# A change to a kernel

A Trainium2 kernel in raw Bass. Each change is traced through the code before it is run; then its result is given, and at the end why.

## The inputs

The reference program's inputs, by name, type and shape:

~~~text
L0_attn_x: float32 [4, 2048, 256]
L0_attn_Wq_down: float32 [256, 1024]
L0_attn_Wk_down: float32 [256, 1024]
L0_attn_Wv_down: float32 [256, 1024]
L0_attn_Wq_up_c: float32 [64, 8]
L0_attn_Wq_up_e: float32 [64, 8]
L0_attn_Wk_up_c: float32 [64, 8]
L0_attn_Wk_up_e: float32 [64, 8]
L0_attn_Wv_up: float32 [64, 16]
L0_attn_Wc: float32 [256, 256]
L0_ffn_W_fc: float32 [1024, 256]
L0_ffn_ln_w: float32 [1024]
L0_ffn_ln_b: float32 [1024]
L0_ffn_W_proj: float32 [256, 1024]
~~~

## The kernel

This version passes the check below. Parts that the changes do not touch are left out, as marked.

~~~python
import concourse.bass as bass
from concourse import mybir
from contextlib import ExitStack
fp32 = mybir.dt.float32
fp16 = mybir.dt.float16
bf16 = mybir.dt.bfloat16
ALU = mybir.AluOpType
ACT = mybir.ActivationFunctionType
AX = mybir.AxisListType
P = 128
B, T, C = 4, 2048, 256
H, L, DH = 16, 64, 16
HID = 1024
CC = C // P
HC = HID // P
CH = 512
NCH = B * T // CH
SUB = CH // P
TC = T // CH
G = 4
# ... lines 21 to 25 left out
LN_EPS = 1e-5
W_EPS = 1e-6
STRIP = 32
def grant(eng, *credits):
    for sem, value in credits:
        eng.nop().then_inc(sem, value)
class Steps:
    def __init__(self, eng, sem, per):
        self.eng, self.sem, self.per, self.n, self.base = eng, sem, per, 0, 0
    def start(self, turn):
        self.base, self.n = turn * self.per, 0
    def done(self, instruction):
        self.n += 1
        instruction.then_inc(self.sem, 1)
    def wait(self):
        self.eng.wait_ge(self.sem, self.base + self.n)
    def end(self):
        assert self.n == self.per, (self.n, self.per)
def wait_apart(eng, spare, sem, count, past, value):
    if not isinstance(count, int):
        count = eng.snap(count)
    eng.reg_mov(spare, count)
    eng.wait_ge(past, value)
    eng.wait_ge(sem, count)
def make_weights(nc, io, w):
# ... lines 51 to 134 stand in the diff
            pool.memset(idh[:, :], 0.0).then_inc(s_pool, 1)
            pool.wait_ge(s_pool, 2)
            for m in (w["ident"], idh):
                pool.affine_select(out=m[:, :], in_=m[:, :], compare_op=ALU.not_equal, fill=1.0, base=0,
                                   pattern=[[-1, P]], channel_multiplier=1).then_inc(s_const, 1)
            pool.memset(ones[:, :], 1.0).then_inc(s_const, 1)
            pool.memset(w["mhalf"][:, :], -0.5).then_inc(s_const, 1)
            pool.memset(w["strip"][:, :, :, :], 0.0).then_inc(s_pool, 1)
# ... lines 143 to 173 stand in the diff
                        dve.tensor_copy(upd[m][r, half, :], up[m][r, :]).then_inc(s_upd, 1)
                        continue
# ... lines 176 to 265 stand in the diff
                        pe.wait_ge(s_tpr, 4 * m + k - 1)
                    for a in range(2):
                        for cc in range(CC):
# ... lines 269 to 310 stand in the diff
            return ctx.enter_context(nc.sbuf_tensor(name, shape, dt))
        def sem(name):
# ... lines 313 to 320 stand in the diff
        rstd = sb("rstd", [P, SUB])
        nmr = sb("nmr", [P, SUB])
        part = [sb(f"part{i}", [P, PARTS, CH], fp16) for i in range(4)]
        rope = sb("rope", [P, CH])
        rot = sb("rot", [P, CH])
        Vs, R = w["Rt"]
        g = sb("g", [P, HC, 2, CH])
        gh = sb("gh", [P, HC, CH], fp16)
        gl = sb("gl", [P, HC, CH], fp16)
# ... lines 330 to 337 left out
        bank = [ctx.enter_context(nc.psum_tensor(f"bank{i}", [P, CH], fp32)) for i in range(8)]
        stats_ready = sem("stats_ready")
        rstd_ready = sem("rstd_ready")
        fvar_ready = sem("fvar_ready")
        frs_ready = sem("frs_ready")
        xn_ready = sem("xn_ready")
        xT_in_psum = sem("xT_in_psum")
        xT_ready = sem("xT_ready")
        xl_ready = sem("xl_ready")
# ... lines 347 to 350 left out
        part_stored = sem("part_stored")
        v_ready = sem("v_ready")
        v_read = sem("v_read")
        v_stored = w["v_stored"]
# ... lines 355 to 364 left out
        R_ready = sem("R_ready")
        R_stored = w["R_stored"]
        steps = sem("dve_steps")
        hidden_bank = [bank[i] for i in (6, 7)]
        strip_bank = bank[4]
        block = ctx.enter_context(nc.Block())
        x_v = io["x"].rearrange("(n s p) c -> n p s c", p=P, s=SUB)
        R_v = scr["R"].rearrange("(n s p) c -> n p s c", p=P, s=SUB)
        V_v = scr["V"].rearrange("n (t s p) c -> n t p s c", p=P, s=SUB)
        qk_v = [scr[m].rearrange("a b (h e) t -> a b h e t", e=DH) for m in ("Q", "K")]
# ... lines 375 to 381 stand in the diff
                if not isinstance(ch, int):
                    sp.dma_start(X[par][:, None, :, :], x_v[bass.ds(ch + 2, 1), :, :, :].rearrange("n p s c -> p n s c"))\
                        .then_inc(x_loaded[par], 16)
                b, t = ch // TC, ch % TC
                def store_part(m, tile):
                    if tile == 0:
                        sp.wait_ge(qk_read, ch * 4 + 2 * m + 1)
# ... lines 389 to 391 left out
                    for a in range(PARTS):
                        for p0, n, e0, ne in rows:
                            dst = qk_v[m][a, bass.ds(b, 1), :, e0:e0 + ne, bass.ds(t * CH, CH)]
                            sp.dma_start(dst, part[2 * m + tile][p0:p0 + n, a, :]).then_inc(part_stored, 16)
# ... lines 396 to 403 left out
                sp.dma_start(R_v[bass.ds(ch, 1), :, :, :].rearrange("n p s c -> p n s c"), R[:, None, :, :])\
                    .then_inc(R_stored, 16)
# ... lines 406 to 411 left out
            for k in range(2):
                sp.wait_ge(x_loaded[k], 16 * (NCH // 2))
            sp.wait_ge(part_stored, 16 + 16 * STORES * NCH)
        @block.gpsimd
        def _(pool):
            def rsqrt(out, in_):
                return pool.tensor_tensor(out=out[:, :], in0=in_[:, :], in1=w["mhalf"][:, :], op=ALU.pow)
            def add_constant(par, loaded):
                pool.wait_ge(x_loaded[par], loaded)
# ... lines 421 to 428 stand in the diff
                    pool.wait_ge(stats_ready, ch + 2)
                    rsqrt(rstd, ve).then_inc(rstd_ready, 1)
                pool.wait_ge(R_ready, ch + 1)
                if not last:
                    add_constant(1 - par, i2 * 16 + 16 + 16 * par)
                pool.wait_ge(fvar_ready, ch + 1)
                rsqrt(frs, fve).then_inc(frs_ready, 1)
# ... lines 436 to 441 left out
        def _(dve):
            me = Steps(dve, steps, 13)
            spare = dve.alloc_register("spare_of_dve")
            def stats(x, loaded, count):
                dve.wait_ge(loaded, count)
                for s in range(SUB):
                    i = dve.bn_stats(st6[:, s, :], x[:, s, :])
                me.done(i)
                wait_apart(dve, spare, steps, me.base + me.n, x_loaded[0], 16)
                for s in range(SUB):
                    i = dve.bn_aggr(mv[:, s, :], st6[:, s, :])
                me.done(i)
                me.wait()
                dve.tensor_scalar(ve[:, :], mv[:, :, 1], LN_EPS, None, ALU.add).then_inc(stats_ready, 1)
            def normalise(x, count):
                dve.wait_ge(rstd_ready, count)
                me.done(dve.scalar_tensor_tensor(out=nmr[:, :], in0=mv[:, :, 0], scalar=-1.0, in1=rstd[:, :],
                                                 op0=ALU.mult, op1=ALU.mult))
                me.wait()
                for s in range(SUB):
                    i = dve.tensor_scalar(xn[:, s, :], x[:, s, :], rstd[:, s:s + 1], nmr[:, s:s + 1],
                                          ALU.mult, ALU.add)
                i.then_inc(xn_ready, 1)
            def low_x(turn):
                for cc in range(CC):
                    dve.wait_ge(xT_ready, turn * CC + cc + 1)
                    dve.tensor_tensor(out=xl[:, cc, :], in0=bank[4 + cc][:, :], in1=xh[:, cc, :], op=ALU.subtract)\
                        .then_inc(xl_ready, 1)
            def low_g(ch, hc):
                dve.wait_ge(gh_ready, ch * HC + hc + 1)
                dve.scalar_tensor_tensor(out=gl[:, hc, :], in0=g[:, hc, 0, :], scalar=w["lnw"][:, hc:hc + 1],
                                         in1=gh[:, hc, :], op0=ALU.mult, op1=ALU.subtract).then_inc(gl_ready, 1)
# ... lines 474 to 478 left out
            def read_rotated(m, ch, t):
                src = bank[2 * m + 1]
# ... lines 481 to 483 left out
                for p0 in (0, 64):
                    i = dve.scalar_tensor_tensor(out=rot[64 - p0:128 - p0, :], in0=src[p0:p0 + 64, :],
                                                 scalar=w["qscale"][p0:p0 + 64, 0:1], in1=w["sin"][p0:p0 + 64, t],
                                                 op0=ALU.mult, op1=ALU.mult)
                i.then_inc(qk_read, 1)
            def split_rotated(m, ch):
                dst = part[2 * m + 1]
                dve.wait_ge(qk_read, ch * 4 + 2 * m + 2)
                me.done(dve.tensor_tensor(out=rope[:, :], in0=rope[:, :], in1=rot[:, :], op=ALU.add))
                me.wait()
                me.done(dve.tensor_copy(dst[:, 0, :], rope[:, :]))
                me.wait()
# ... lines 496 to 509 stand in the diff
                if not last:
                    stats(X[1 - par], x_loaded[1 - par], i2 * 16 + 16 + 16 * par)
                for hc in range(2, 5):
                    low_g(ch, hc)
                if not last:
                    dve.wait_ge(xT_in_psum, ch * 2 + 2)
                    normalise(X[1 - par], ch + 2)
# ... lines 517 to 532 left out
                    dve.scalar_tensor_tensor(out=ft[:, s, :], in0=w["NB"][:, :], scalar=fst[:, s, 0:1],
                                             in1=bank[s][:, 0:C], op0=ALU.mult, op1=ALU.add).then_inc(ffn_read, 1)
# ... lines 535 to 539 left out
                me.done(dve.tensor_scalar(frw[:, :], frs[:, :], w["wmax"][:, 0:1], None, ALU.mult))
# ... lines 541 to 556 left out
        def _(act):
            def xT_evac(turn):
                for cc in range(CC):
                    act.wait_ge(xT_in_psum, turn * 2 + cc + 1)
                    act.activation(xh[:, cc, :], bank[4 + cc][:, :], ACT.Copy).then_inc(xT_ready, 1)
            def high(m, ch):
                act.wait_ge(part_stored, ch * (16 * STORES) + 16)
                act.wait_ge(qk_ready, ch * 4 + 2 * m + 1)
                act.activation(part[2 * m][:, 0, :], bank[2 * m][:, :], ACT.Copy, scale=w["qscale"][:, 0:1]).then_inc(high_ready, 1)
# ... lines 566 to 572 stand in the diff
                        act.wait_ge(h_ready, ch * HC + hc + 1)
                        act.activation(g[:, hc, 0, :], hidden_bank[hc % 2][:, :], ACT.Gelu).then_inc(h_read, 1)
                    if hc:
                        act.wait_ge(h_read, ch * HC + hc + 2)
                        act.activation(gh[:, hc - 1, :], g[:, hc - 1, 0, :], ACT.Copy, scale=w["lnw"][:, hc - 1:hc])\
                            .then_inc(gh_ready, 1)
                        act.activation(g[:, hc - 1, 1, :], g[:, hc - 1, 0, :], ACT.Square).then_inc(g2_ready, 1)
                    if hc == 6:
                        high(0, ch)
                high(1, ch)
                act.wait_ge(v_stored, ch * (16 * QB) + 16)
                for k in range(2):
                    act.wait_ge(v_ready, ch * 2 + k + 1)
                    act.activation(Vs[:, 2 * k:2 * k + 2, :], hidden_bank[k][:, :].rearrange("p (s c) -> p s c", s=2),
                                   ACT.Copy, scale=w["pall"][:, 2:3]).then_inc(v_read, 1)
# ... lines 588 to 594 left out
        def _(pe):
            def transposes(turn):
                pe.wait_ge(xn_ready, turn + 1)
                for cc in range(CC):
                    for s in range(SUB):
                        i = pe.transpose(bank[4 + cc][:, s * P:(s + 1) * P], xn[:, s, cc * P:(cc + 1) * P], w["ident"][:, :])
                    i.then_inc(xT_in_psum, 1)
# ... lines 602 to 607 left out
            def sum_strips(ch):
                pe.wait_ge(g2_ready, ch * HC + HC)
# ... lines 610 to 615 left out
            def query_keys(ch, t, cc):
                if cc == 0:
                    pe.wait_ge(ffn_read, ch * 4 + t + 1)
                for k, (half, x) in enumerate((("WQKh", xh), ("WQKh", xl), ("WQKl", xh))):
                    i = pe.matmul(bank[t][:, :], lhsT=w[half][:, cc, t * P:(t + 1) * P], rhs=x[:, cc, :],
                                  start=cc + k == 0, stop=cc + k == CC + 1)
                if cc == CC - 1:
                    i.then_inc(qk_ready, 1)
            def hidden_means(s):
                pe.matmul(bank[s][:, C:C + 2], lhsT=strips[:, s * P:(s + 1) * P], rhs=w["mean_cols"][:, :], start=True, stop=True)\
# ... lines 626 to 632 stand in the diff
                    if hc >= HC // 2:
                        query_keys(ch, (hc - HC // 2) // 2, hc % 2)
                    pe.wait_ge(h_read, ch * HC + hc + 1)
                    for k, (cc, x) in enumerate(((0, xh), (1, xh), (0, xl), (1, xl))):
                        i = pe.matmul(hidden_bank[hc % 2][:, :], lhsT=w["WF"][:, cc, hc * P:(hc + 1) * P], rhs=x[:, cc, :],
                                      start=k == 0, stop=k == 3)
                    i.then_inc(h_ready, 1)
# ... lines 640 to 642 left out
                pe.wait_ge(h_read, (ch + 1) * HC + 2)
# ... lines 644 to 666 left out
ST, SM, PT = 2, 3, 8
# ... lines 668 to 707 left out
NE = len(SEQ)
# ... lines 709 to 724 left out
def score_units():
    units, steps = [], []
    for c in range(TC):
        wide = [j for j in range(SUB * c + 1)]
        for j in wide:
            first = len(units)
            units += [(c, ((hp, j, CH, 0),)) for hp in range(G // 2)]
            steps.append((c, ((j, CH, ((first, 0), (first + 1, 0))),)))
        d, first = SUB * c, len(units)
# ... lines 734 to 771 left out
TURNED, TURNED_BACK, LAST_OWN = NE + 1 + 4 * SUB, NE + 2 + 4 * SUB, NE + 3 + 4 * SUB
# ... lines 773 to 800 left out
def load_qk(sp, scr, quad, q, k, loaded):
    b, hq = quad // QB, quad % QB
    for name, dst, rows in (("Q", q, QROWS), ("K", k, KROWS)):
        for r, a in enumerate(rows):
            src = scr[name].rearrange("a b (q p g e) t -> a b q g e p t", p=G // 2, g=2, e=DH)[a]
# ... lines 806 to 811 left out
def attention(nc, io, w, scr):
    with ExitStack() as ctx:
        def sb(name, shape, dt=fp32):
            return ctx.enter_context(nc.sbuf_tensor(name, shape, dt))
        def sem(name):
            return ctx.enter_context(nc.semaphore(name))
        Q = [w["Q0"]] + [sb(f"Q{i}", [P, G // 2, T], fp16) for i in range(1, SLOTS)]
        K = [w["K0"]] + [sb(f"K{i}", [P, G // 2, T], fp16) for i in range(1, SLOTS)]
        Vr = sb("V_raw", [P, T // P, G * DH])
        V = [sb(f"V{i}", [P, T // P, G, 2 * DH]) for i in range(VSLOTS)]
# ... lines 822 to 824 left out
        ones = sb("ones_b", [P, CH], fp16)
# ... lines 826 to 845 left out
        sm = [ctx.enter_context(nc.psum_tensor(f"sm{i}", [P, CH], fp32)) for i in range(SM)]
# ... lines 847 to 908 left out
        def _(sp):
            def load_v(quad):
                src = scr["V"].rearrange("n (j p) d -> n p j d", p=P)
                src = src[quad] if isinstance(quad, int) else \
# ... lines 913 to 920 left out
            def load_kc(quad):
                b, hq = quad // QB, quad % QB
                sp.wait_ge(apart_steps, 5 * quad - 3) if quad else sp.wait_ge(kc_made, 1)
                for r, a in enumerate(KROWS):
                    src = scr["K"].rearrange("a b (q p g e) t -> a b q g e p t", p=G // 2, g=2, e=DH)[1 - a]
# ... lines 926 to 1083 left out
            def normalise(quad, half):
                pool.wait_ge(inverse_spread, 16 * G * (2 * quad + half + 1))
                y = Yc[quad // QB % 2][:, quad % QB // 2, WIDE * half:WIDE * (half + 1)]
                pool.tensor_tensor(out=y, in0=y, in1=spread[half][:, :], op=ALU.mult).then_inc(normed, 1)
# ... lines 1088 to 1171 left out
        def _(dve):
# ... lines 1173 to 1191 left out
            def add(quad, slot, e, g, s):
# ... lines 1193 to 1199 left out
            def take(quad, slot, e, last):
# ... lines 1201 to 1209 left out
                def best(h, t, k):
                    row = (h % 2) * (G // 2) + h // 2
# ... lines 1212 to 1266 left out
            turned = sm[(slot * NE + TURNED) % SM][:, :].rearrange("p (s h k) -> p s h k", s=SUB, h=G)
# ... lines 1268 to 1283 left out
        def _(pe):
# ... lines 1285 to 1295 left out
            half = {"last": 1}
            def both_halves():
                first = 1 - half["last"]
# ... lines 1299 to 1408 left out
def build(nc, io):
    scr = {
        "Q": nc.dram_tensor("scratch_q", (PARTS, B, H * DH, T), fp16).ap(),
        "K": nc.dram_tensor("scratch_k", (PARTS, B, H * DH, T), fp16).ap(),
        "V": nc.dram_tensor("scratch_v", (NQ, T, G * DH), fp32).ap(),
        "R": nc.dram_tensor("scratch_r", (B * T, C), fp32).ap(),
        "L": nc.dram_tensor("scratch_l", (2 * NQ, G, WIDE), fp32).ap(),
        "I": nc.dram_tensor("scratch_i", (2 * NQ, G, WIDE), fp32).ap(),
    }
    with ExitStack() as ctx:
        w = {"ident": ctx.enter_context(nc.sbuf_tensor("ident", [P, P], fp32)),
             "Q0": ctx.enter_context(nc.sbuf_tensor("Q0", [P, G // 2, T], fp16)),
             "K0": ctx.enter_context(nc.sbuf_tensor("K0", [P, G // 2, T], fp16)),
             "qk_loaded0": ctx.enter_context(nc.semaphore("qk_loaded0")),
             "Rt": [ctx.enter_context(nc.sbuf_tensor(f"Rt{i}", [P, SUB, C], fp32)) for i in range(2)],
             "v_stored": ctx.enter_context(nc.semaphore("v_stored")),
             "R_stored": ctx.enter_context(nc.semaphore("R_stored"))}
        with ExitStack() as early:
# ... lines 1427 to 1433 stand in the diff
            w["X"] = [early.enter_context(nc.sbuf_tensor(f"x{i}", [P, SUB, C], fp32)) for i in range(2)]
            w["x_loaded"] = [early.enter_context(nc.semaphore(f"x_loaded{i}")) for i in range(2)]
            make_weights(nc, io, w)
            project_and_feed_forward(nc, io, w, scr)
        attention(nc, io, w, scr)
_INS = {"x": "L0_attn_x", "Wq_down": "L0_attn_Wq_down", "Wk_down": "L0_attn_Wk_down", "Wv_down": "L0_attn_Wv_down",
        "Wq_up_c": "L0_attn_Wq_up_c", "Wq_up_e": "L0_attn_Wq_up_e", "Wk_up_c": "L0_attn_Wk_up_c",
        "Wk_up_e": "L0_attn_Wk_up_e", "Wv_up": "L0_attn_Wv_up", "Wc": "L0_attn_Wc", "W_fc": "L0_ffn_W_fc",
        "ln_w": "L0_ffn_ln_w", "ln_b": "L0_ffn_ln_b", "W_proj": "L0_ffn_W_proj"}
def _rope_tables():
    import numpy as np
    half = DH // 2
# ... lines 1446 to 1448 left out
    cos, sin = [f(emb)[:, dim].T.astype(np.float32) for f in (np.cos, np.sin)]
    return np.ascontiguousarray(cos), np.concatenate([sin[64:], -sin[:64]])
def kernel(**inputs):
# ... lines 1452 to 1456 left out
    arrays, io = {}, {}
    for short, name in _INS.items():
        arrays[f"in_{short}"] = _np.ascontiguousarray(inputs[name])
    shape = arrays["in_x"].shape
    arrays["in_x"] = arrays["in_x"].reshape(-1, shape[-1])
    arrays["in_cos"], arrays["in_sin"] = _rope_tables()
    for name, a in arrays.items():
        io[name[3:]] = nc.dram_tensor(name, a.shape, _mybir.dt.from_np(a.dtype), kind="ExternalInput").ap()
    io["out"] = nc.dram_tensor("out_0", arrays["in_x"].shape, _mybir.dt.float32, kind="ExternalOutput").ap()
# ... lines 1466 to 1468 left out
~~~

## The check

Each version is built for the chip and then run in the instruction-level simulator with its race detector on. The run must end, and the outputs must be finite and agree with the reference within bounds. A version can fail by a data race, a semaphore race, a deadlock, NaN or inf, wrong values, a read of memory that it has not written, or a refusal by the build. The simulator fills memory that was never written with NaN and refuses most reads of bytes that still belong to an earlier tile. The race detector takes semaphore waits and drains, with what follows from them, as order. Queue order serves between TensorE's matmuls and transposes, except in the row-tile case below; on another engine it does not order a compute instruction's write after an earlier compute instruction's read, whatever the distance. It also counts as data races, when nothing orders them, two engines on one PSUM bank and 32-partition quadrant, reads included; two matmuls from different row tiles of one tiling mode into one bank and quadrant; and two Pool instructions in which different Q7 cores both read or both write the same 16 partitions, the cores being counted from each operand's start partition. A wait on an engine's compute instruction covers its earlier compute instructions. Most reads of SBUF or PSUM bytes last written under another tensor's name are refused, padding included.

## Change 1, to the kernel above

~~~diff
--- before.py
+++ after.py
@@ -51,84 +51,116 @@
     with ExitStack() as ctx:
         def sb(name, shape, dt=fp32):
             return ctx.enter_context(nc.sbuf_tensor(name, shape, dt))
+        def ps(name, shape, dt=fp32):
+            return ctx.enter_context(nc.psum_tensor(name, shape, dt))
         def sem(name):
             return ctx.enter_context(nc.semaphore(name))
         down = [sb(f"w_down{m}", [P, CC, H * L]) for m in range(3)]
         downT = sb("w_downT", [P, H // 2, C])
         up = [sb(f"w_up{m}", [P, 16]) for m in range(3)]
         upd = [sb(f"w_upd{m}", [P, 2, DH]) for m in range(3)]
+        foldT = sb("w_foldT", [P, 2, C])
         fc = sb("w_fc_raw", [P, HC, C])
         pj = sb("w_proj_raw", [P, CC, HID])
+        pabs = sb("w_proj_abs", [P, CC, HID], fp16)
         fneg = sb("w_fneg", [P, HC, C], fp16)
         fter = sb("w_fter", [P, HC, C], fp16)
         pneg = sb("w_pneg", [P, CC, HID], fp16)
         pter = sb("w_pter", [P, CC, HID], fp16)
-        lnw = sb("w_lnw", [P, HC])
-        lnb = sb("w_lnb", [P, HC])
-        wb = sb("w_bias_rows", [P, HC, C])
-        ww = sb("w_scale_rows", [P, HC, C])
-        wrec = sb("w_wrec", [P, 1])
-        wmax = sb("w_wmax", [P, 1])
+        ln = sb("w_ln", [P, 2, HC])
+        lnn = sb("w_ln_normal", [P, 2, HC])
+        lns = sb("w_ln_split", [P, 2, HC, 2], fp16)
+        csum = sb("w_column_parts", [2, 2, C])
+        lmax = sb("w_ln_max", [P, 2])
+        lall = sb("w_ln_all", [P, 2])
+        lrec = sb("w_ln_rec", [P, 2])
+        lrow = sb("w_ln_row", [2, 1])
+        ldiag = sb("w_ln_diag", [2, 2])
         asum = sb("w_asum", [P, 2])
         thr = sb("w_thr", [P, 2])
         nthr = sb("w_nthr", [P, 2])
         ones = sb("w_ones", [P, P])
         pmax = sb("w_pmax", [P, 3])
+        prow = [sb(f"w_prow{i}", [2, 1]) for i in range(2)]
+        pdiag = [sb(f"w_pdiag{i}", [2, 2]) for i in range(2)]
         prec = sb("w_prec", [P, 3])
         qkrec = sb("w_qkrec", [P, 1])
         wqk = sb("w_qk_raw", [P, CC, 4 * P])
         wv = sb("w_v_raw", [P, CC, C])
         idh = sb("w_idh", [P, P], fp16)
-        tp = [ctx.enter_context(nc.psum_tensor(f"wp_t{i}", [P, CH], fp32)) for i in range(2)]
-        fo = [ctx.enter_context(nc.psum_tensor(f"wp_f{i}", [P, CH], fp32)) for i in range(2)]
-        th = [ctx.enter_context(nc.psum_tensor(f"wp_h{i}", [P, 1024], fp16)) for i in range(2)]
-        sm = ctx.enter_context(nc.psum_tensor("wp_s", [P, CH], fp32))
+        xn = sb("w_xn", [P, SUB, C])
+        st6 = sb("w_st6", [P, SUB, 6])
+        mv = sb("w_mv", [P, SUB, 2])
+        ve = sb("w_ve", [P, SUB])
+        rstd = sb("w_rstd", [P, SUB])
+        nmr = sb("w_nmr", [P, SUB])
+        xh, xl = w["xh"], w["xl"]
+        tp = [ps(f"wp_t{i}", [P, CH]) for i in range(2)]
+        fo = ps("wp_fo", [P, CH])
+        fq = ps("wp_fq", [P, CH])
+        th = [ps(f"wp_h{i}", [P, 1024], fp16) for i in range(2)]
+        sm = ps("wp_s", [P, CH])
+        xp = ps("wp_x", [P, CH])
         s_down = [sem(f"w_down_loaded{m}") for m in range(3)]
-        s_up = sem("w_up_loaded")
-        s_ff = sem("w_ff_loaded")
-        s_misc = sem("w_misc_loaded")
+        s_up = [sem(f"w_up_loaded{m}") for m in range(3)]
+        s_fc = sem("w_fc_loaded")
+        s_pj = sem("w_proj_loaded")
+        s_ln = sem("w_ln_loaded")
+        s_rope = sem("w_rope_loaded")
         s_const = sem("w_const_ready")
         s_pool = sem("w_pool_steps")
         s_dve = sem("w_dve_steps")
         s_upd = sem("w_upd_ready")
         s_asum = sem("w_asum_ready")
+        s_asump = sem("w_asum_proj_ready")
         s_sum = sem("w_sum_ready")
         s_ter = sem("w_ternary_ready")
         s_tp = sem("w_transposed")
         s_tpr = sem("w_transposed_read")
         s_fo = sem("w_folded")
         s_for = sem("w_folded_read")
+        s_fq = sem("w_folded_back")
+        s_fqr = sem("w_folded_back_read")
         s_th = sem("w_ternary_transposed")
         s_thr = sem("w_ternary_transposed_read")
+        s_lmax = sem("w_ln_max_rows")
+        s_lrow = sem("w_ln_max_row")
+        s_ldiag = sem("w_ln_max_diag")
+        s_lall = sem("w_ln_max_all")
+        s_split = sem("w_ln_split_ready")
         s_cs = sem("w_column_sums")
-        s_wmax = sem("w_wmax_rows")
-        s_wall = sem("w_wmax_all")
+        s_csr = sem("w_column_sums_read")
+        s_cb = sem("w_column_sums_all")
         s_pmax = sem("w_projection_max_rows")
+        s_prow = sem("w_projection_max_row")
+        s_pdiag = sem("w_projection_max_diag")
         s_pall = sem("w_projection_max_all")
         s_qkrec = sem("w_qk_reciprocal")
         s_qscale = sem("w_qk_scale")
+        s_stats = sem("w_stats_ready")
+        s_rstd = sem("w_rstd_ready")
+        s_xn = sem("w_xn_ready")
+        s_xT = sem("w_xT_in_psum")
+        s_xh = sem("w_xh_ready")
+        s_xl = sem("w_xl_ready")
         block = ctx.enter_context(nc.Block())
         ups = [("Wq_up_c", "Wq_up_e"), ("Wk_up_c", "Wk_up_e"), ("Wv_up",)]
+        UPD = (4, 8, 10)
         @block.sync
         def _(sp):
-            sp.dma_start(fc[:, :, :], io["W_fc"].rearrange("(p a) c -> p a c", a=HC)).then_inc(s_ff, 16)
-            sp.dma_start(pj[:, :, :], io["W_proj"].rearrange("(a p) h -> p a h", p=P)).then_inc(s_ff, 16)
-            for m, names in enumerate(ups):
-                for half in range(2):
-                    for k, name in enumerate(names):
-                        wide = io[name].shape[1]
-                        sp.dma_start(up[m][64 * half:64 * half + 64, k * wide:(k + 1) * wide],
-                                     io[name]).then_inc(s_up, 16)
-            for m, name in enumerate(("Wq_down", "Wk_down", "Wv_down")):
+            x_v = io["x"].rearrange("(n s p) c -> n p s c", p=P, s=SUB)
+            def load_down(m, name):
                 sp.dma_start(down[m][:, :, :], io[name].rearrange("(a p) n -> p a n", p=P)).then_inc(s_down[m], 16)
-            sp.dma_start(lnw[:, :], io["ln_w"].rearrange("(p a) -> p a", a=HC)).then_inc(s_misc, 16)
-            sp.dma_start(lnb[:, :], io["ln_b"].rearrange("(p a) -> p a", a=HC)).then_inc(s_misc, 16)
-            sp.dma_start(w["cos"][:, :], io["cos"]).then_inc(s_misc, 16)
-            sp.dma_start(w["sin"][:, :], io["sin"]).then_inc(s_misc, 16)
-            x_v = io["x"].rearrange("(n s p) c -> n p s c", p=P, s=SUB)
-            for k in range(2):
-                sp.dma_start(w["X"][k][:, :, :], x_v[k]).then_inc(w["x_loaded"][k], 16)
-            sp.wait_ge(s_misc, 64)
+            sp.dma_start(fc[:, :, :], io["W_fc"].rearrange("(p a) c -> p a c", a=HC)).then_inc(s_fc, 16)
+            load_down(0, "Wq_down")
+            sp.dma_start(pj[:, :, :], io["W_proj"].rearrange("(a p) h -> p a h", p=P)).then_inc(s_pj, 16)
+            load_down(1, "Wk_down")
+            sp.dma_start(w["X"][0][:, :, :], x_v[0]).then_inc(w["x_loaded"][0], 16)
+            load_down(2, "Wv_down")
+            sp.dma_start(w["cos"][:, :], io["cos"]).then_inc(s_rope, 16)
+            sp.dma_start(w["sin"][:, :], io["sin"]).then_inc(s_rope, 16)
+            sp.dma_start(w["X"][1][:, :, :], x_v[1]).then_inc(w["x_loaded"][1], 16)
+            sp.wait_ge(s_rope, 32)
         @block.gpsimd
         def _(pool):
             pool.memset(w["ident"][:, :], 0.0).then_inc(s_pool, 1)
@@ -143,31 +175,18 @@
             pool.wait_ge(s_pool, 3)
             for k in range(2):
                 pool.memset(w["strip"][:, k, :, k:k + 1], 1.0).then_inc(s_const, 1)
-            pool.wait_ge(s_wmax, 1)
-            pool.partition_all_reduce(w["wall"][:, :], wmax[:, :], P, bass.bass_isa.ReduceOp.max).then_inc(s_wall, 1)
-            pool.wait_ge(s_pmax, 3)
-            pool.partition_all_reduce(w["pall"][:, :], pmax[:, :], P, bass.bass_isa.ReduceOp.max).then_inc(s_pall, 1)
+            pool.wait_ge(s_const, 6)
+            pool.tensor_tensor(out=rstd[:, :], in0=ones[:, 0:SUB], in1=w["mhalf"][:, :], op=ALU.pow).then_inc(s_pool, 1)
+            pool.wait_ge(s_stats, 1)
+            pool.wait_ge(s_pool, 4)
+            pool.tensor_tensor(out=rstd[:, :], in0=ve[:, :], in1=w["mhalf"][:, :], op=ALU.pow).then_inc(s_rstd, 1)
             pool.wait_ge(s_qkrec, 1)
-            pool.wait_ge(s_const, 6)
             pool.tensor_tensor(out=w["qscale"][:, :], in0=qkrec[:, :], in1=w["mhalf"][:, 0:1], op=ALU.pow).then_inc(s_qscale, 1)
         @block.vector
         def _(dve):
             me = Steps(dve, s_dve, 0)
-            for m in range(3):
-                me.done(dve.memset(upd[m][:, :, :], 0.0))
-            dve.wait_ge(s_const, 2)
-            me.done(dve.tensor_reduce(out=w["mean_cols"][:, :], in_=w["ident"][:, :].rearrange("p (a k) -> p k a", k=2), axis=AX.X,
-                                      op=ALU.add))
-            me.wait()
-            me.done(dve.tensor_scalar(w["mean_cols"][:, :], w["mean_cols"][:, :], 2.0 / (STRIP * HID), None, ALU.mult))
-            dve.wait_ge(s_ff, 32)
-            dve.tensor_reduce(out=asum[:, 0:1], in_=fc[:, :, :], axis=AX.XY, op=ALU.add,
-                              apply_absolute_value=True).then_inc(s_asum, 1)
-            dve.tensor_reduce(out=asum[:, 1:2], in_=pj[:, :, :], axis=AX.XY, op=ALU.add,
-                              apply_absolute_value=True).then_inc(s_asum, 1)
-            dve.wait_ge(s_up, 16 * 10)
-            me.wait()
-            for m in range(3):
+            def spread_up(m):
+                dve.wait_ge(s_up[m], 16 * 2 * len(ups[m]))
                 for half in range(2):
                     r = slice(64 * half, 64 * half + 64)
                     if m == 2:
@@ -176,90 +195,188 @@
                     eo = up[m][r, 8:16].rearrange("p (d g) -> p g d", g=2)
                     dve.tensor_copy(upd[m][r, half, 0:8], up[m][r, 0:8]).then_inc(s_upd, 1)
                     dve.tensor_copy(upd[m][r, half, 8:16].rearrange("p (g d) -> p g d", g=2), eo).then_inc(s_upd, 1)
-            dve.wait_ge(s_sum, 1)
-            me.done(dve.tensor_scalar(thr[:, :], sm[:, 0:2], 0.5 / (HID * C), 0.5 * W_EPS, ALU.mult, ALU.add))
-            me.wait()
-            me.done(dve.tensor_scalar(nthr[:, :], thr[:, :], -1.0, None, ALU.mult))
-            me.wait()
-            for n, (raw, neg, ter) in enumerate(((fc, fneg, fter), (pj, pneg, pter))):
+            def threshold(n):
+                dve.wait_ge(s_sum, n + 1)
+                me.done(dve.tensor_scalar(thr[:, n:n + 1], sm[:, n:n + 1], 0.5 / (HID * C), 0.5 * W_EPS, ALU.mult, ALU.add))
+                me.wait()
+                me.done(dve.tensor_scalar(nthr[:, n:n + 1], thr[:, n:n + 1], -1.0, None, ALU.mult))
+                me.wait()
+            def ternary(n, raw, neg, ter):
                 flat = [t[:, :, :].rearrange("p a b -> p (a b)") for t in (raw, neg, ter)]
                 me.done(dve.tensor_scalar(flat[1], flat[0], nthr[:, n:n + 1], None, ALU.is_lt))
                 me.wait()
                 dve.scalar_tensor_tensor(out=flat[2], in0=flat[0], scalar=thr[:, n:n + 1], in1=flat[1],
                                          op0=ALU.is_gt, op1=ALU.subtract).then_inc(s_ter, 1)
-            dve.wait_ge(s_misc, 64)
-            dve.tensor_reduce(out=wmax[:, :], in_=lnw[:, :], axis=AX.X, op=ALU.max, apply_absolute_value=True)\
-                .then_inc(s_wmax, 1)
-            dve.wait_ge(s_wall, 1)
-            me.done(dve.tensor_scalar(w["wmax"][:, :], w["wall"][:, :], 1e-30, None, ALU.max))
+            def max_diagonal(k, turned, row, diag, ready):
+                me.done(dve.tensor_reduce(out=row[0:k, :], in_=turned, axis=AX.X, op=ALU.max))
+                me.wait()
+                dve.tensor_scalar(diag[0:k, 0:k], w["ident"][0:k, 0:k], row[0:k, 0:1], None, ALU.mult).then_inc(ready, 1)
+            def low_x(cc):
+                dve.wait_ge(s_xh, cc + 1)
+                dve.tensor_tensor(out=xl[:, cc, :], in0=xp[:, :], in1=xh[:, cc, :], op=ALU.subtract).then_inc(s_xl, 1)
+            for m in range(3):
+                me.done(dve.memset(upd[m][:, :, :], 0.0))
+            dve.wait_ge(s_const, 2)
+            me.done(dve.tensor_reduce(out=w["mean_cols"][:, :], in_=w["ident"][:, :].rearrange("p (a k) -> p k a", k=2), axis=AX.X,
+                                      op=ALU.add))
             me.wait()
-            me.done(dve.reciprocal(wrec[:, :], w["wmax"][:, :]))
+            me.done(dve.tensor_scalar(w["mean_cols"][:, :], w["mean_cols"][:, :], 2.0 / (STRIP * HID), None, ALU.mult))
             me.wait()
-            me.done(dve.tensor_scalar(w["lnw"][:, :], lnw[:, :], wrec[:, 0:1], None, ALU.mult))
+            dve.wait_ge(s_fc, 16)
+            dve.tensor_reduce(out=asum[:, 0:1], in_=fc[:, :, :], axis=AX.XY, op=ALU.add,
+                              apply_absolute_value=True).then_inc(s_asum, 1)
+            spread_up(0)
+            threshold(0)
+            ternary(0, fc, fneg, fter)
+            dve.wait_ge(s_ln, 32)
+            dve.tensor_reduce(out=lmax[:, :], in_=ln[:, :, :], axis=AX.X, op=ALU.max, apply_absolute_value=True)\
+                .then_inc(s_lmax, 1)
+            spread_up(1)
+            spread_up(2)
+            dve.wait_ge(w["x_loaded"][0], 16)
+            for s in range(SUB):
+                i = dve.bn_stats(st6[:, s, :], w["X"][0][:, s, :])
+            me.done(i)
             me.wait()
-            for n in range(2):
-                dve.wait_ge(s_th, n + 1)
-                dve.tensor_copy(w["WF"][:, n, :], th[n % 2][:, :]).then_inc(s_thr, 1)
-            for n in range(2):
-                dve.wait_ge(s_th, 3 + n)
-                for k in range(4):
-                    hc = 4 * n + k
-                    src = th[n % 2][:, k * C:(k + 1) * C]
-                    dve.tensor_copy(w["WP"][:, hc, :], src)
-                    dve.tensor_scalar(ww[:, hc, :], src, w["lnw"][:, hc:hc + 1], None, ALU.mult)
-                    i = dve.tensor_scalar(wb[:, hc, :], src, lnb[:, hc:hc + 1], None, ALU.mult)
-                i.then_inc(s_thr, 1)
-            dve.wait_ge(s_for, 6)
+            for s in range(SUB):
+                i = dve.bn_aggr(mv[:, s, :], st6[:, s, :])
+            me.done(i)
+            me.wait()
+            dve.tensor_scalar(ve[:, :], mv[:, :, 1], LN_EPS, None, ALU.add).then_inc(s_stats, 1)
+            threshold(1)
+            ternary(1, pj, pneg, pter)
+            dve.wait_ge(s_rstd, 1)
+            me.done(dve.scalar_tensor_tensor(out=nmr[:, :], in0=mv[:, :, 0], scalar=-1.0, in1=rstd[:, :],
+                                             op0=ALU.mult, op1=ALU.mult))
+            me.wait()
+            for s in range(SUB):
+                i = dve.tensor_scalar(xn[:, s, :], w["X"][0][:, s, :], rstd[:, s:s + 1], nmr[:, s:s + 1], ALU.mult, ALU.add)
+            i.then_inc(s_xn, 1)
+            dve.wait_ge(s_lrow, 1)
+            max_diagonal(2, sm[0:2, P:2 * P], lrow, ldiag, s_ldiag)
+            dve.wait_ge(s_lall, 1)
+            me.done(dve.tensor_scalar(lall[:, :], sm[:, 2:4], 1e-30, None, ALU.max))
+            me.wait()
+            dve.tensor_copy(w["wmax"][:, :], lall[:, 0:1])
+            me.done(dve.reciprocal(lrec[:, :], lall[:, :]))
+            me.wait()
+            for k in range(2):
+                me.done(dve.tensor_scalar(lnn[:, k, :], ln[:, k, :], lrec[:, k:k + 1], None, ALU.mult))
+            me.wait()
+            dve.tensor_copy(w["lnw"][:, :], lnn[:, 0, :])
+            me.done(dve.tensor_copy(lns[:, :, :, 0], lnn[:, :, :]))
+            me.wait()
+            dve.tensor_tensor(out=lns[:, :, :, 1], in0=lnn[:, :, :], in1=lns[:, :, :, 0], op=ALU.subtract).then_inc(s_split, 1)
             raws = [wqk[:, :, 0:2 * P], wqk[:, :, 2 * P:4 * P], wv[:, :, :]]
             highs = [w["WQKh"][:, :, 0:2 * P], w["WQKh"][:, :, 2 * P:4 * P], w["WVh"][:, :, :]]
             lows = [w["WQKl"][:, :, 0:2 * P], w["WQKl"][:, :, 2 * P:4 * P], w["WVl"][:, :, :]]
-            for m in range(3):
-                dve.tensor_reduce(out=pmax[:, m:m + 1], in_=raws[m], axis=AX.XY, op=ALU.max, apply_absolute_value=True).then_inc(s_pmax, 1)
-            dve.wait_ge(s_pall, 1)
-            me.done(dve.tensor_scalar(w["pall"][:, :], w["pall"][:, :], 1e-30, None, ALU.max))
-            me.wait()
-            me.done(dve.reciprocal(prec[:, :], w["pall"][:, :]))
-            me.wait()
+            def row_max(m):
+                dve.wait_ge(s_fqr, m + 1)
+                dve.tensor_reduce(out=pmax[:, m:m + 1], in_=raws[m], axis=AX.XY, op=ALU.max, apply_absolute_value=True)\
+                    .then_inc(s_pmax, 1)
+            def turned_max(i, m0, k):
+                dve.wait_ge(s_prow, i + 1)
+                max_diagonal(k, sm[0:k, (2 + i) * P:(3 + i) * P], prow[i], pdiag[i], s_pdiag)
+            def reciprocals(i, m0, k):
+                dve.wait_ge(s_pall, i + 1)
+                me.done(dve.tensor_scalar(w["pall"][:, m0:m0 + k], sm[:, 4 + m0:4 + m0 + k], 1e-30, None, ALU.max))
+                me.wait()
+                me.done(dve.reciprocal(prec[:, m0:m0 + k], w["pall"][:, m0:m0 + k]))
+                me.wait()
+            def split(ms):
+                for m in ms:
+                    me.done(dve.tensor_scalar(highs[m], raws[m], prec[:, m:m + 1], None, ALU.mult))
+                me.wait()
+                for m in ms:
+                    dve.scalar_tensor_tensor(out=lows[m], in0=raws[m], scalar=prec[:, m:m + 1], in1=highs[m],
+                                             op0=ALU.mult, op1=ALU.subtract)
+            row_max(0)
+            low_x(0)
+            row_max(1)
+            turned_max(0, 0, 2)
+            low_x(1)
+            reciprocals(0, 0, 2)
             dve.tensor_tensor(out=qkrec[:, :], in0=prec[:, 0:1], in1=prec[:, 1:2], op=ALU.mult).then_inc(s_qkrec, 1)
-            for m in range(3):
-                me.done(dve.tensor_scalar(highs[m], raws[m], prec[:, m:m + 1], None, ALU.mult))
-            me.wait()
-            for m in range(3):
-                dve.scalar_tensor_tensor(out=lows[m], in0=raws[m], scalar=prec[:, m:m + 1], in1=highs[m], op0=ALU.mult, op1=ALU.subtract)
+            split((0, 1))
+            row_max(2)
+            turned_max(1, 2, 1)
+            dve.wait_ge(s_cs, 1)
+            dve.tensor_copy(csum[:, :, :], tp[1][0:2, :].rearrange("p (k c) -> p k c", k=2)).then_inc(s_csr, 1)
+            reciprocals(1, 2, 1)
+            split((2,))
+            dve.wait_ge(s_cb, 1)
+            dve.tensor_scalar(w["NB"][:, :], tp[0][:, 0:C], -1.0, None, ALU.mult)
+            dve.tensor_scalar(w["CB"][:, :], tp[0][:, C:2 * C], lall[:, 1:2], None, ALU.mult)
             dve.wait_ge(s_qscale, 1)
-            dve.wait_ge(s_cs, 1)
-            dve.tensor_scalar(w["NB"][:, :], sm[:, 0:C], -1.0, None, ALU.mult)
-            dve.tensor_copy(w["CB"][:, :], sm[:, C:2 * C]).then_inc(s_cs, 1)
         @block.scalar
         def _(act):
-            for m in range(3):
+            def load_up(m):
+                for half in range(2):
+                    for k, name in enumerate(ups[m]):
+                        wide = io[name].shape[1]
+                        act.dma_start(up[m][64 * half:64 * half + 64, k * wide:(k + 1) * wide],
+                                      io[name]).then_inc(s_up[m], 16)
+            def turned_evac(m):
                 for k in range(4):
                     act.wait_ge(s_tp, 4 * m + k + 1)
                     if m and k == 0:
-                        act.wait_ge(s_fo, 2 * m)
+                        act.wait_ge(s_fo, m)
                     act.activation(downT[:, 2 * k:2 * k + 2, :],
                                    tp[k % 2][:, :].rearrange("p (a c) -> p a c", a=2), ACT.Copy).then_inc(s_tpr, 1)
+            def folded_evac(m):
+                act.wait_ge(s_fo, m + 1)
+                if m:
+                    act.wait_ge(s_fq, m)
+                act.activation(foldT[:, :, :], fo[:, :].rearrange("p (a c) -> p a c", a=2), ACT.Copy).then_inc(s_for, 1)
+            def weights_evac(m):
+                act.wait_ge(s_fq, m + 1)
+                if m == 2:
+                    act.activation(wv[:, :, :], fq[:, :].rearrange("p (a c) -> p a c", a=2), ACT.Copy).then_inc(s_fqr, 1)
+                    return
+                scale = float(DH) ** -0.5 if m == 0 else 1.0
+                base = m * 2 * P
                 for cc in range(CC):
-                    act.wait_ge(s_fo, 2 * m + cc + 1)
-                    if m == 2:
-                        act.activation(wv[:, cc, :], fo[cc][:, 0:C], ACT.Copy).then_inc(s_for, 1)
-                        continue
-                    scale = float(DH) ** -0.5 if m == 0 else 1.0
-                    base = m * 2 * P
-                    src = fo[cc][:, 0:H * DH].rearrange("p (h e) -> p h e", e=DH)
+                    src = fq[:, cc * C:(cc + 1) * C].rearrange("p (h e) -> p h e", e=DH)
                     act.activation(wqk[:, cc, base:base + P].rearrange("p (h e) -> p h e", e=8),
                                    src[:, :, 0:8], ACT.Copy, scale=scale)
                     for g in range(2):
                         i = act.activation(
                             wqk[:, cc, base + P + 64 * g:base + P + 64 * (g + 1)].rearrange("p (h d) -> p h d", d=4),
                             src[:, :, 8 + 4 * g:12 + 4 * g], ACT.Copy, scale=scale)
-                    i.then_inc(s_for, 1)
+                i.then_inc(s_fqr, 1)
+            def high_x(cc):
+                act.wait_ge(s_xT, cc + 1)
+                act.activation(xh[:, cc, :], xp[:, :], ACT.Copy).then_inc(s_xh, 1)
+            load_up(0)
+            act.dma_start(ln[:, 0, :], io["ln_w"].rearrange("(p a) -> p a", a=HC)).then_inc(s_ln, 16)
+            act.dma_start(ln[:, 1, :], io["ln_b"].rearrange("(p a) -> p a", a=HC)).then_inc(s_ln, 16)
+            load_up(1)
+            load_up(2)
+            turned_evac(0)
+            act.wait_ge(s_pj, 16)
+            act.activation(pabs[:, :, :], pj[:, :, :], ACT.Abs, accum_out=asum[:, 1:2]).then_inc(s_asump, 1)
+            folded_evac(0)
+            for n in range(2):
+                act.wait_ge(s_th, n + 1)
+                act.activation(w["WF"][:, n, :], th[n][:, :], ACT.Copy).then_inc(s_thr, 1)
+            weights_evac(0)
+            turned_evac(1)
+            high_x(0)
+            folded_evac(1)
+            weights_evac(1)
+            for n in range(2):
+                act.wait_ge(s_th, 3 + n)
+                act.activation(w["WP"][:, 4 * n:4 * n + 4, :], th[n][:, :].rearrange("p (a c) -> p a c", a=4), ACT.Copy)\
+                    .then_inc(s_thr, 1)
+            high_x(1)
+            turned_evac(2)
+            folded_evac(2)
+            weights_evac(2)
         @block.tensor
         def _(pe):
-            pe.wait_ge(s_const, 3)
-            pe.wait_ge(s_asum, 2)
-            pe.matmul(sm[:, 0:2], lhsT=ones[:, :], rhs=asum[:, :], start=True, stop=True).then_inc(s_sum, 1)
-            def fold(m):
+            def total(n):
+                pe.matmul(sm[:, n:n + 1], lhsT=ones[:, :], rhs=asum[:, n:n + 1], start=True, stop=True).then_inc(s_sum, 1)
+            def turn_down(m):
                 pe.wait_ge(s_down[m], 16)
                 for k in range(4):
                     if 4 * m + k >= 2:
@@ -269,42 +386,87 @@
                             i = pe.transpose(tp[k % 2][:, a * C + cc * P:a * C + (cc + 1) * P],
                                              down[m][:, cc, (2 * k + a) * P:(2 * k + a + 1) * P], w["ident"][:, :])
                     i.then_inc(s_tp, 1)
-                pe.wait_ge(s_tpr, 4 * m + 4)
-                if m == 0:
-                    pe.wait_ge(s_upd, 10)
+            def fold(m):
+                pe.wait_ge(s_upd, UPD[m])
+                if m:
+                    pe.wait_ge(s_for, m)
                 n = 2 * DH
+                for hp in range(H // 2):
+                    if hp % 2 == 0:
+                        pe.wait_ge(s_tpr, 4 * m + hp // 2 + 1)
+                    q = hp % 4
+                    i = pe.matmul(fo[n * q:n * (q + 1), (hp // 4) * C:(hp // 4 + 1) * C], lhsT=upd[m][:, :, :].rearrange("p a n -> p (a n)"),
+                                  rhs=downT[:, hp, :], start=True, stop=True, tile_position=(0, n * q))
+                i.then_inc(s_fo, 1)
+            def turn_back(m):
+                pe.wait_ge(s_for, m + 1)
+                if m:
+                    pe.wait_ge(s_fqr, m)
                 for cc in range(CC):
-                    if m:
-                        pe.wait_ge(s_for, 2 * (m - 1) + cc + 1)
-                    for hp in range(H // 2):
-                        i = pe.matmul(fo[cc][:, hp * n:(hp + 1) * n], lhsT=downT[:, hp, cc * P:(cc + 1) * P],
-                                      rhs=upd[m][:, :, :].rearrange("p a n -> p (a n)"), start=True, stop=True)
-                    i.then_inc(s_fo, 1)
+                    for j in range(2):
+                        i = pe.transpose(fq[:, cc * C + j * P:cc * C + (j + 1) * P], foldT[:, j, cc * P:(cc + 1) * P], w["ident"][:, :])
+                i.then_inc(s_fq, 1)
             def transpose_fc():
-                pe.wait_ge(s_ter, 2)
+                pe.wait_ge(s_ter, 1)
                 for cc in range(CC):
                     for hc in range(HC):
                         i = pe.transpose(th[cc][:, hc * P:(hc + 1) * P], fter[:, hc, cc * P:(cc + 1) * P], idh[:, :])
                     i.then_inc(s_th, 1)
             def transpose_proj():
                 pv = pter[:, :, :].rearrange("p a (q k) -> p a k q", k=HC)
+                pe.wait_ge(s_ter, 2)
                 for n in range(2):
                     pe.wait_ge(s_thr, n + 1)
                     for k in range(4):
                         for oc in range(2):
                             i = pe.transpose(th[n][:, k * C + oc * P:k * C + (oc + 1) * P], pv[:, oc, 4 * n + k, :], idh[:, :])
                     i.then_inc(s_th, 1)
+            def transpose_x(cc):
+                pe.wait_ge(s_xn, 1)
+                if cc:
+                    pe.wait_ge(s_xl, cc)
+                for s in range(SUB):
+                    i = pe.transpose(xp[:, s * P:(s + 1) * P], xn[:, s, cc * P:(cc + 1) * P], w["ident"][:, :])
+                i.then_inc(s_xT, 1)
+            pe.wait_ge(s_const, 3)
+            pe.wait_ge(s_asum, 1)
+            total(0)
+            turn_down(0)
+            pe.wait_ge(s_lmax, 1)
+            pe.matmul(sm[0:2, P:2 * P], lhsT=lmax[:, :], rhs=w["ident"][:, :], start=True, stop=True).then_inc(s_lrow, 1)
+            pe.wait_ge(s_asump, 1)
+            total(1)
             fold(0)
             transpose_fc()
+            turn_back(0)
+            turn_down(1)
             fold(1)
+            transpose_x(0)
+            turn_back(1)
+            pe.wait_ge(s_ldiag, 1)
+            pe.matmul(sm[:, 2:4], lhsT=ones[0:2, :], rhs=ldiag[:, :], start=True, stop=True).then_inc(s_lall, 1)
             transpose_proj()
+            turn_down(2)
+            transpose_x(1)
+            pe.wait_ge(s_pmax, 2)
+            pe.matmul(sm[0:2, 2 * P:3 * P], lhsT=pmax[:, 0:2], rhs=w["ident"][:, :], start=True, stop=True).then_inc(s_prow, 1)
             fold(2)
+            pe.wait_ge(s_pdiag, 1)
+            pe.matmul(sm[:, 4:6], lhsT=ones[0:2, :], rhs=pdiag[0][:, :], start=True, stop=True).then_inc(s_pall, 1)
+            turn_back(2)
+            pe.wait_ge(s_split, 1)
             pe.wait_ge(s_thr, 4)
-            for hc in range(HC):
-                pe.matmul(sm[:, 0:C], lhsT=ones[:, :], rhs=ww[:, hc, :], start=hc == 0, stop=hc == HC - 1)
-            for hc in range(HC):
-                i = pe.matmul(sm[:, C:2 * C], lhsT=ones[:, :], rhs=wb[:, hc, :], start=hc == 0, stop=hc == HC - 1)
+            for k in range(2):
+                for hc in range(HC):
+                    i = pe.matmul(tp[1][0:2, k * C:(k + 1) * C], lhsT=lns[:, k, hc, :], rhs=w["WP"][:, hc, :], start=hc == 0, stop=hc == HC - 1)
             i.then_inc(s_cs, 1)
+            pe.wait_ge(s_pmax, 3)
+            pe.matmul(sm[0:1, 3 * P:4 * P], lhsT=pmax[:, 2:3], rhs=w["ident"][:, :], start=True, stop=True).then_inc(s_prow, 1)
+            pe.wait_ge(s_pdiag, 2)
+            pe.matmul(sm[:, 6:7], lhsT=ones[0:1, :], rhs=pdiag[1][0:1, 0:1], start=True, stop=True).then_inc(s_pall, 1)
+            pe.wait_ge(s_csr, 1)
+            pe.matmul(tp[0][:, :], lhsT=ones[0:2, :], rhs=csum[:, :, :].rearrange("p k c -> p (k c)"), start=True, stop=True)\
+                .then_inc(s_cb, 1)
 def project_and_feed_forward(nc, io, w, scr):
     with ExitStack() as ctx:
         def sb(name, shape, dt=fp32):
@@ -313,8 +475,7 @@
             return ctx.enter_context(nc.semaphore(name))
         X, x_loaded = w["X"], w["x_loaded"]
         xn = sb("xn", [P, SUB, C])
-        xh = sb("xh", [P, CC, CH], fp16)
-        xl = sb("xl", [P, CC, CH], fp16)
+        xh, xl = w["xh"], w["xl"]
         st6 = sb("st6", [P, SUB, 6])
         mv = sb("mv", [P, SUB, 2])
         ve = sb("ve", [P, SUB])
@@ -375,7 +536,8 @@
         STORES = 2 * 3 * PARTS
         @block.sync
         def _(sp):
-            grant(sp, (R_ready, 1), (R_stored, 16), (v_stored, 16), (part_stored, 16))
+            grant(sp, (xl_ready, CC), (stats_ready, 1), (rstd_ready, 1), (xn_ready, 1), (xT_in_psum, CC), (xT_ready, CC),
+                  (R_ready, 1), (R_stored, 16), (v_stored, 16), (part_stored, 16))
             def body(ch, par):
                 sp.wait_ge(xn_ready, ch + 1)
                 sp.wait_ge(xc_ready, ch + 1)
@@ -421,8 +583,6 @@
                 pool.tensor_tensor(out=xc[par][:, :, :], in0=X[par][:, :, :],
                                    in1=w["CB"][:, None, :].to_broadcast([P, SUB, C]), op=ALU.add).then_inc(xc_ready, 1)
             add_constant(0, 16)
-            pool.wait_ge(stats_ready, 1)
-            rsqrt(rstd, ve).then_inc(rstd_ready, 1)
             def body(i2, par, last):
                 ch = i2 * 2 + par
                 if not last:
@@ -496,14 +656,9 @@
                 dve.tensor_tensor(out=dst[:, 1, :], in0=rope[:, :], in1=dst[:, 0, :], op=ALU.subtract)\
                     .then_inc(part_ready, 1)
             dve.memset(xn[:, 0, 0:1], 0.0).then_inc(ffn_read, 4)
-            stats(X[0], x_loaded[0], 16)
-            normalise(X[0], 1)
-            low_x(0)
-            first = me.n
             def body(i2, par, last):
                 ch = i2 * 2 + par
                 me.start(ch)
-                me.base = me.base + first
                 t = bass.ds((ch % TC) * CH, CH)
                 for hc in range(2):
                     low_g(ch, hc)
@@ -566,7 +721,6 @@
             def strips_evac(ch):
                 act.wait_ge(strips_summed, ch + 1)
                 act.activation(strips[:, :], strip_bank[:, :], ACT.Copy).then_inc(strips_ready, 1)
-            xT_evac(0)
             def body(ch, last):
                 for hc in range(HC + 1):
                     if hc < HC:
@@ -626,7 +780,6 @@
                     .then_inc(ffn_ready, 1)
             pe.matmul(bank[6][:, 0:1], lhsT=w["ident"][:, :], rhs=w["ident"][:, 0:1], start=True, stop=True)\
                 .then_inc(h_read, 2)
-            transposes(0)
             def body(ch, last):
                 pe.wait_ge(xl_ready, ch * CC + CC)
                 for hc in range(HC):
@@ -1427,7 +1580,8 @@
             for name, shape, dt in (("mhalf", [P, SUB], fp32), ("mean_cols", [P, 2], fp32), ("strip", [P, 2, STRIP // 2, 2], fp32),
                                     ("WQKh", [P, CC, 4 * P], fp16), ("WQKl", [P, CC, 4 * P], fp16), ("qscale", [P, 1], fp32),
                                     ("pall", [P, 3], fp32),
-                                    ("lnw", [P, HC], fp32), ("wmax", [P, 1], fp32), ("wall", [P, 1], fp32),
+                                    ("lnw", [P, HC], fp32), ("wmax", [P, 1], fp32),
+                                    ("xh", [P, CC, CH], fp16), ("xl", [P, CC, CH], fp16),
                                     ("WVh", [P, CC, C], fp16), ("WVl", [P, CC, C], fp16), ("WF", [P, CC, HID], fp16), ("WP", [P, HC, C], fp16),
                                     ("NB", [P, C], fp32), ("CB", [P, C], fp32), ("cos", [P, T], fp32), ("sin", [P, T], fp32)):
                 w[name] = early.enter_context(nc.sbuf_tensor("w" + name, shape, dt))
~~~

### Trace

1. The diff in order.
   - Allocations: PSUM becomes tp×2, fo, fq, th×2, sm, xp. SBUF adds foldT, pabs, ln*, csum, prow/pdiag and a first-chunk xn/st6/mv/ve/rstd/nmr; wb and ww go. About 25 semaphores are added.
   - SP: load order changes; `up` and `ln` loads move to ACT.
   - Pool: both `partition_all_reduce` calls go; two `pow` calls are added.
   - DVE: thresholds split per matrix; maxima go through sm and a diagonal; first-chunk statistics, xn and xl are added.
   - ACT: evacuations of tp, fo, fq, th and xp, plus an Abs with accumulator.
   - PE: fold is turned round with column tiles; turn_back, transpose_x and small sm matmuls are added.
   - Second phase: chunk-0 work is removed and replaced by grants; xh/xl come from `w`; `first` goes; `wall` goes.

2. PSUM space. tp 2, fo 1, fq 1, th 2 (1024 fp16 = 2 KiB each), sm 1, xp 1 make 8 banks of 2 KiB, which is the limit. SBUF loses 16 KiB in wb/ww and gains roughly as much; the weight phase totals near 156 KiB. No refusal arises here.

3. Pool counters. s_pool is 1, 2 from the two memsets, 3 from strip, then 4 from the first `pow`. s_const is 2 affine_selects, ones, mhalf and 2 strip columns = 6, so `pool.wait_ge(s_const, 6)` can be met. rstd is written twice, and `pool.wait_ge(s_pool, 4)` separates the writes.

4. Operands of fold. n = 32, q = 0..3, output partitions 32q:32q+32, tile_position (0, 32q), K = 128. Every tile has row 0, so the different-row-tile conflict does not apply; the Trainium skill's PSUM page lets different column tiles use one bank. hp = 0 lands at fo[0:32, 0:256], hp = 4 at fo[0:32, 256:512], hp = 7 at fo[96:128, 256:512]. turn_back places j = 0, 1 side by side, so columns are heads 0..15 by 16. s_upd reaches 4, 8, 10, as `UPD` states.

5. Bank sm, PE writing against DVE reading. total(0) is read by threshold(0); the next write waits for s_lmax, raised after that read. lrow and total(1) precede the ldiag wait, and DVE's reads of them precede s_ldiag. The s_lall result is read before pmax is raised. The prow, pall and second prow steps are gated by s_pmax 2, s_pdiag 1, s_pmax 3 and s_pdiag 2. Each closes. A later `start=True` clears only bits, not data.

6. Other banks. fo is gated by `s_for, m`, fq by `s_fqr, m`, th by `s_thr, n + 1`. xp goes from PE to ACT (s_xT) to DVE (s_xh) and back to PE (s_xl). tp[1] is reused for column sums after fold(2) has waited for s_tpr 12; tp[0] likewise. No collision appears.

7. Values. WP partition q, slot hc is hidden row 8q + hc, matching `"(p a) -> p a"` of ln. CB is rescaled by `lall[:, 1:2]`. An all-zero ln_b gives 0 × 1e30 = 0. `accum_out` of Abs sums fp32 results over the free dims, so pabs being fp16 does not touch asum.

8. Progress is next: can the in-order queues of PE and ACT block each other? First trip, turn_down(0): k = 0, 1 do not wait; k = 2 waits for `s_tpr` 4·0+2−1 = 1, and k = 3 for 2. ACT is in turned_evac(0) right after its loads and supplies both.

9. Middle trip, turn_down(1): waits are 3, 4, 5, 6. s_tpr is 4 after turned_evac(0). ACT then does Abs, folded_evac(0) (s_fo 1), two WF evacuations (s_th 1, 2) and weights_evac(0) (s_fq 1), all issued by PE before turn_down(1). It enters turned_evac(1), so 5 and 6 arrive. Next, ACT's high_x(0) waits for s_xT 1. PE reaches transpose_x(0) after fold(1), which needs only s_tpr 8 and s_upd 8. That closes.

10. turn_back(1) needs s_for 2 (folded_evac(1)) and s_fqr 1; both come. The ldiag wait: DVE reaches it after xn and s_lrow, no later event needed. transpose_proj waits for s_ter 2 and s_thr 1, 2, all met. It raises s_th to 3 and 4.

11. Last trip. PE's order is `transpose_proj()`, `turn_down(2)`, `transpose_x(1)`. In turn_down(2) the printed `pe.wait_ge(s_tpr, 4 * m + k - 1)` gives 7, 8, 9, 10 for k = 0..3. With s_tpr at 8 after turned_evac(1), k = 0 and 1 pass, raising s_tp to 10, and k = 2 needs s_tpr ≥ 9.

12. Who raises s_tpr to 9? Only turned_evac(2), at k = 0. ACT's order is weights_evac(1), the WP loop (s_th 3, 4), `high_x(1)`, then `turned_evac(2)`. high_x(1) does `act.wait_ge(s_xT, cc + 1)`, which is s_xT ≥ 2. s_xT is raised once per transpose_x; transpose_x(0) gave 1, and the second raise is in transpose_x(1), which stands after turn_down(2) on PE.

13. Could anything break the circle? The Trainium skill's TensorE page says only LDWEIGHTS may be pulled ahead while MATMULs stay in program order, so transpose_x(1) cannot pass the blocked wait. ACT's queue is strict FIFO. No other instruction raises s_tpr or s_xT. DVE has passed or can pass low_x(0), then stops at `s_prow` 1, which PE raises only after transpose_x(1). The circle is PE at s_tpr 9 → ACT at s_xT 2 → PE.

14. Second phase, briefly: the grants cover xl_ready 2, xn_ready 1, xT_in_psum 2, xT_ready 2, stats_ready 1 and rstd_ready 1, matching the removed chunk-0 work. xh/xl keep one tensor name. These lines are not reached.

15. Weighing. The small-matmul and first-chunk accesses close on their waits. The circle of steps 11 to 13 depends on no timing and holds on every schedule, before the weight block ends. The forecast is that the run stops with PE, ACT and DVE waiting for ever.

Verdict before the run: it deadlocks (chance of passing: 3 in 100).

### Result

The version deadlocked.

~~~text
DeadlockException: Deadlock detected!
simulate(): machine quiescent with 35 timeline(s) still parked — deadlock:
  core 0 I-172: parked on SemWait { wait: SyncWait { sync_type: semaphore, id: 140, ant_name: Some("w_projection_max_row"), wait_mode: sem_ge_imm, wait_value: Some(1), wait_reg: None }, receive_overhead_ns: 7 }
  core 0 I-271: parked on SemWait { wait: SyncWait { sync_type: semaphore, id: 148, ant_name: Some("w_xT_in_psum"), wait_mode: sem_ge_imm, wait_value: Some(2), wait_reg: None }, receive_overhead_ns: 8 }
[cut]
~~~

## Trying a fix

Steps 11 to 13 found it. The message's first line is DVE at `s_prow` 1 (`w_projection_max_row`), downstream; its second is ACT at `s_xT` 2. The rest is cut. ACT must serve `turned_evac(2)` before `high_x(1)`, PE's own order.

~~~diff
--- before.py
+++ after.py
@@ -369,6 +369,6 @@
                 act.activation(w["WP"][:, 4 * n:4 * n + 4, :], th[n][:, :].rearrange("p (a c) -> p a c", a=4), ACT.Copy)\
                     .then_inc(s_thr, 1)
+            turned_evac(2)
             high_x(1)
-            turned_evac(2)
             folded_evac(2)
             weights_evac(2)
~~~

`turned_evac(2)` needs `s_fo` 2 and `s_tp` 9 to 12, so `s_tpr` reaches 9 and 10 and PE arrives at `transpose_x(1)`. Its `s_xl` 1 comes from `low_x(0)`; `high_x(1)` then frees DVE's `low_x(1)`, and the later waits follow in order. No count or allocation changes, and each PSUM bank keeps its waits. The remaining risk is a fault in the second phase that the run had not reached. Chance of passing: 87 in 100.

The patched version passed the check.

The pass confirms that the crossed order was the fault and that the code which the first run had not reached holds too, for the checker; the patched version was not run on a chip. The remaining risk was wider than the second phase that the try named: PE had not run the weight block from k = 2 of `turn_down(2)` on either. The patch cures the circle and keeps the whole change. It only moves ACT's second copy out of `xp` behind the four copies of `turned_evac(2)`. "ACT must serve" is too strong: PE's `transpose_x(1)` could go ahead of `turn_down(2)` instead.

## Why change 1 failed

Each queue waits in program order, so two engines that supply each other stop for ever when each waits for a result that the other issues only behind its own blocked wait. The Trainium skill's TensorE page keeps MATMULs in order and calls ACT strict FIFO, so a chip would likely hang too (not run). The earlier kernel had no first-chunk transposes among these folds; both engines went through m in the same order.

The trace in hindsight. The forecast was right, by the true cause. Steps 11 to 13 decided it, and the message confirms the ACT wait and the DVE stop that step 13 named.

One number is off. Step 2: "the weight phase totals near 156 KiB"; the printed shapes add to about 152.6 KiB, which changes nothing. Step 9 says that fold(1) "needs only s_tpr 8 and s_upd 8"; it also waits for `s_for` 1 through `pe.wait_ge(s_for, m)`. `folded_evac(0)` supplies that before ACT enters `turned_evac(1)`, so the step's conclusion holds.

The patched version's pass settles, for the checker, the bank, value and grant doubts of steps 4 to 7 and 14. Step 14 rested partly on left-out second-phase lines. The run showed no second fault.

To carry over. When work is interleaved into two in-order engine queues that hand buffers back and forth, write both orders side by side and check that no wait in one queue needs an event that stands in the other queue behind a wait for something the first queue issues only later. Two buffer slots let the orders differ a little: here the producer passed two pieces and stopped at the third.
